# Gated graph message passing with scatters, convolutions and layer norms

A Trainium2 kernel in raw Bass, and a series of changes to it. Each change is traced through the code, then its result is given.

The kernel divides 200,000 edges into 1664 tiles of 128 by destination block, then runs several message passes over them in 208 pairs of four-tile halves. In the first pass SP loads edge features into `EA`, Pool gathers rows of `table0` into `G`, PE multiplies, DVE adds, Activation applies GELU and a gate, and PE and DVE sum the results into `AGG` with one-hot matrices `S`. A later pass scatters messages with accumulating DMAs into eight zeroed DRAM buffers `copy`, which SP reads back for summing. The node updates run over 25 chunks in software-pipelined loops built by `skewed`. Every order between engines and DMAs comes from explicit semaphore counts, several of which carry an initial credit.

## The inputs

The reference program's inputs, by name, type and shape:

~~~text
x: float32 [12500, 96]
src: int32 [200000]
dst: int32 [200000]
edge_attr_32: float32 [200000, 32]
edge_weight: float32 [200000]
L0_gnn_mW1: float32 [128, 96]
L0_gnn_mb1: float32 [96]
L0_gnn_mW2: float32 [96, 96]
L0_gnn_mb2: float32 [96]
L0_gnn_gW1: float32 [128, 96]
L0_gnn_gb1: float32 [96]
L0_gnn_gW2: float32 [96, 1]
L0_gnn_gb2: float32 [1]
L0_gnn_uW1: float32 [192, 96]
L0_gnn_ub1: float32 [96]
L0_gnn_uW2: float32 [96, 96]
L0_gnn_ub2: float32 [96]
L0_gnn_ln_g: float32 [96]
L0_gnn_ln_b: float32 [96]
L2_gnn_W1: float32 [96, 96]
L2_gnn_b1: float32 [96]
L2_gnn_W2: float32 [96, 96]
L2_gnn_b2: float32 [96]
L2_gnn_bn_gamma: float32 [96]
L2_gnn_bn_beta: float32 [96]
L2_gnn_bn_mean: float32 [96]
L2_gnn_bn_var: float32 [96]
L3_gnn_mlp_w: float32 [96, 192]
L3_gnn_mlp_b: float32 [96]
~~~

## The kernel

This version passes the check below. Parts that the changes do not touch are left out, as marked.

~~~python
import concourse.bass as bass
from concourse import mybir
from contextlib import ExitStack
N = 12500
F = 96
EF = 32
E = 200000
P = 128
EPS = 1e-5
NB = 100
NREAL = -(-N // P)
NPAD = NB * P
BINS = NREAL + 1
T0_SLOTS = 5
T0_ROUNDS = NB // (2 * T0_SLOTS)
BINS_DVE = BINS - (T0_SLOTS + 1) * T0_ROUNDS
BINS_ROUND = 3
COPIES = 8
TPM = 1568
EPAD = P * TPM
TILES = 1664
assert (E + 127 * NREAL) // P <= TILES and TILES % P == 0 and EPAD - E >= P and TPM % 8 == 0
TCH = TILES // P
TCOL = TILES + 8
HALF = 4
HALVES = TILES // HALF
PAIRS = HALVES // 2
STAGES = HALVES + 2
MW = 98
CH = 4
CHUNKS = NB // CH
def build(nc, a, out):
    f32, i32, bf16 = mybir.dt.float32, mybir.dt.int32, mybir.dt.bfloat16
    ALU = mybir.AluOpType
    ACT = mybir.ActivationFunctionType
    AX = mybir.AxisListType
    DVE = mybir.EngineType.DVE
    SPE = mybir.EngineType.SP
    ds = bass.ds
    ctx = ExitStack()
    with ctx:
        def sb(name, shape, dt=f32):
            return ctx.enter_context(nc.sbuf_tensor(name, shape, dt))
        def sem(name):
            return ctx.enter_context(nc.semaphore(name))
        table0 = nc.dram_tensor("table0", (NPAD, 2 * F), f32).ap()
        table = {i: nc.dram_tensor(f"table{i}", (NPAD, F), f32).ap() for i in (2, 3, 4)}
        copy = [nc.dram_tensor(f"copy{i}", (NPAD + P, F), f32).ap() for i in range(COPIES)]
        tile_dram = nc.dram_tensor("tile_dram", (2 * TCH, P), i32).ap()
        X = sb("X", [P, NB, F])
        AGG = sb("AGG", [P, NB, MW])
        BIG = sb("BIG", [P, NB * F])
        MD = sb("MD", [P, 3, TCOL])
        tile_row = sb("tile_row", [1, 2 * TILES], i32)
        G = sb("G", [P, 8, 2 * F])
        Z = sb("Z", [P, 8, 2 * F])
        H = sb("H", [P, 8, 2 * F + 1])
        M = sb("M", [P, 8, MW])
        S = sb("S", [P, 8, P])
        CT = sb("CT", [P, 8, P])
        EA = CT[0:EF, :, :]
        zeros = sb("zeros", [P, 960])
        prod = sb("prod", [P, HALF, F])
        idx_st = sb("idx_st", [P, 8], i32)
        glin = sb("glin", [P, 8])
        gth = sb("gth", [P, 8])
        gate = sb("gate", [P, 8])
        iota_row = sb("iota_row", [P, P])
        iota_i = sb("iota_i", [P, P], i32)
        tile_id = sb("tile_id", [P, TCH])
        tile_id_i = sb("tile_id_i", [P, TCH], i32)
        part_i = sb("part_i", [P, P], i32)
        ident = sb("ident", [P, P])
        earlier = sb("earlier", [P, P])
        ones = sb("ones", [P, P])
        cnt = sb("cnt", [P, BINS])
        minus_bin = sb("minus_bin", [P, P])
        row_f = sb("row_f", [P, 6, BINS])
        row_i = sb("row_i", [P, 2, BINS], i32)
# ... lines 80 to 92 left out
        WE = sb("WE", [EF, 2 * F])
# ... lines 94 to 113 left out
        AS = Gf[:, 0:CH * 97].rearrange("p (k f) -> p k f", k=CH)
        XS = Gf[:, 512:512 + CH * F].rearrange("p (k f) -> p k f", k=CH)
        AT = Zf[0:F + 1, 0:CH * P]
        XT = Zf[0:F + 1, 512:1024]
        GT = Zf[0:F, 1024:1536]
        UT = Hf[0:F + 1, 0:512]
        YT = Hf[0:F, 512:1024]
        DIAG = Zf[:, 0:8 * P].rearrange("p (t e) -> p t e", e=P)
        SAME = Hf[:, 0:8 * P].rearrange("p (t e) -> p t e", e=P)
        MSG = Gf[:, 0:8 * F].rearrange("p (t f) -> p t f", f=F)
# ... lines 124 to 128 left out
        ROWS = BIG[:, 0:3 * TCH * P].rearrange("p (k c e) -> p k c e", k=3, e=P)
        ROWI = BIG[:, 3 * TCH * P:5 * TCH * P].bitcast(i32).rearrange("p (k c e) -> p k c e", k=2, e=P)
        AC = AGG[:, :, :].rearrange("p b f -> p (b f)")[:, 0:NB * F].rearrange("p (b f) -> p b f", f=F)
        TX = BIG[:, :].rearrange("p (b f) -> p b f", f=F)
# ... lines 133 to 135 left out
        LOADS = 28
        PS = [ctx.enter_context(nc.psum_tensor(f"bank{i}", [P, 512], f32)) for i in range(8)]
# ... lines 138 to 216 left out
        def chain(eng, semaphore):
            count = [0]
            def step(ins):
                count[0] += 1
                ins.then_inc(semaphore, 1)
                eng.wait_ge(semaphore, count[0])
            return step
        def table_view(ap):
            return ap.rearrange("(p b) f -> p b f", p=P)
        def meta(k, t0, n):
            return MD[:, k, ds(t0, n)]
        def skewed(eng, total, parts):
            lags = max(lag for _, lag in parts)
            def round_(c):
                for part, lag in parts:
                    if not isinstance(c, int) or 0 <= c - lag < total:
                        part(c - lag)
            for c in range(lags):
                round_(c)
            with eng.Fori(lags, total) as c:
                round_(c)
            for c in range(total, total + lags):
                round_(c)
        def turn(p):
            return p if p == 0 else p - 1
        WEIGHTED = (False, True, False, False, True)
        @block.sync
        def _(sp):
            sp.dma_start(pm_dst, a["dst"].rearrange("(p t) -> p t", p=P)).then_inc(s_pm, 16)
            loads = [
                (W0[0:F, 0:F], a["gW1"][0:F, :]), (W0[0:F, F:2 * F], a["mW1"][0:F, :]),
# ... lines 248 to 252 left out
                (U1x[:, :], a["uW1"][0:F, :]), (U1g[:, :], a["uW1"][F:2 * F, :]),
                (U2[0:F, :], a["uW2"]), (U2[F:F + 1, :], a["ub2"].unsqueeze(0)),
                (lng[:, :], a["ln_g"].partition_broadcast(P)), (lnb[:, :], a["ln_b"].partition_broadcast(P)),
                (C1[:, :], a["W1"]), (C2[:, :], a["W2"]), (b2r[:, :], a["b2"].partition_broadcast(P)),
                (L3x[0:F, :], a["mlp_wT"][0:F, :]), (L3x[F:F + 1, :], a["mlp_b"].unsqueeze(0)),
                (L3g[:, :], a["mlp_wT"][F:2 * F, :]),
            ] + [(vec[:, i:i + 1], a[n].unsqueeze(1)) for i, n in enumerate(("ub1", "b1", "bn_gamma", "bn_beta", "bn_mean", "bn_var"))]
            for o, i in loads:
                sp.dma_start(o, i).then_inc(s_load, 16)
            assert len(loads) == LOADS
            with sp.Fori(0, T0_ROUNDS) as i:
                for j in range(T0_SLOTS):
                    sp.wait_ge(t0_mm, i * T0_SLOTS + j + 1)
                    sp.nop(nofuse=True)
                    sp.dma_start(T0X[j][0:F, :], a["xT"][:, ds(i * (T0_SLOTS * 2 * P) + j * 2 * P, 2 * P)]).then_inc(s_xt[j], 16)
            sp.dma_start(X[:, :, :], a["x"]).then_inc(s_x, 16)
            sp.wait_ge(trow_out, 1)
            sp.dma_start(tile_dram, tp_i[:, :]).then_inc(s_trow, 16)
            sp.wait_ge(s_trow, 16)
            sp.dma_start(tile_row[0:1, :], tile_dram.rearrange("(o c) p -> o (c p)", o=1)).then_inc(s_trow, 16)
            sp.wait_ge(s_trow, 32)
            with sp.Fori(0, PAIRS) as i:
                _, first = nc.values_load_multi_w_load_instructions(
                    tile_row[0:1, ds(i * 8 + TILES, 8)], engines=[SPE], min_val=0, max_val=EPAD - P,
                    skip_runtime_bounds_check_because="DVE clamps the first edge to EPAD - 128")
                for h in range(2):
                    sp.wait_ge(z_mm, i * 2 + h + 1)
                    sp.nop(nofuse=True)
                    for u in range(HALF):
                        sp.dma_start(EA[:, HALF * h + u, :], a["eaT"][:, ds(first[HALF * h + u], P)]).then_inc(s_ea[h], 16)
            sp.wait_ge(pass_done, 1)
            with sp.Fori(0, CHUNKS) as k:
                sp.wait_ge(p_u, k + 1)
                sp.nop(nofuse=True)
                sp.dma_start(XT[0:F, :], a["xT"][:, ds(k * (CH * P), CH * P)]).then_inc(s_xc, 16)
            for k in range(COPIES):
                sp.wait_ge(s_sc[k], 16 * PAIRS)
            for k in range(COPIES):
                if k >= 2:
                    sp.wait_ge(copy_added, k - 1)
                sp.dma_start((AC, TX)[k % 2], table_view(copy[k][0:NPAD, :])).then_inc(s_back[k % 2], 16)
            for p, on_chip in ((2, TX), (3, TX), (4, X[:, :, :])):
                sp.wait_ge(x_ready, p)
                sp.dma_start(table_view(table[p]), on_chip).then_inc(s_table, 16)
            sp.wait_ge(x_ready, 5)
            sp.dma_start(out, X[:, :, :]).then_inc(s_out, 16)
            sp.wait_ge(s_out, 16)
        @block.gpsimd
        def _(pool):
            pool.iota(iota_i[:, :], pattern=[[1, P]], base=0, channel_multiplier=0).then_inc(const_ready, 1)
            pool.iota(part_i[:, :], pattern=[[0, P]], base=0, channel_multiplier=1).then_inc(const_ready, 1)
            pool.iota(tile_id_i[:, :], pattern=[[P, TCH]], base=0, channel_multiplier=1).then_inc(const_ready, 1)
            pool.memset(ones[:, :], 1.0).then_inc(const_ready, 1)
            pool.memset(H[:, :, 2 * F:2 * F + 1], 1.0).then_inc(const_ready, 1)
            pool.memset(M[:, :, MW - 1:MW], 1.0).then_inc(const_ready, 1)
            pool.memset(zeros[:, :], 0.0).then_inc(const_ready, 1)
            pool.memset(AGG[:, :, :], 0.0).then_inc(const_ready, 1)
            pool.iota(spare_i[:, :], pattern=[[0, 1]], base=NPAD, channel_multiplier=1).then_inc(const_ready, 1)
            pool.memset(MD[:, :, TILES:TCOL], 0.0).then_inc(const_ready, 1)
            pool.memset(eps[:, :], EPS).then_inc(const_ready, 1)
            pool.memset(half[:, :], 0.5).then_inc(const_ready, 1)
            pool.wait_ge(tiles_known, 1)
            pool.nop(nofuse=True)
            for c in range(TCH):
                for k, n in enumerate(("src", "dst", "w")):
                    o = ROWS[:, k, c, :] if k == 2 else ROWS[:, k, c, :].bitcast(i32)
                    pool.indirect_dma_start(out=o, out_offset=None, in_=a[n].rearrange("(n a) -> n a", a=1),
                                            in_offset=bass.IndirectOffsetOnAxis(ap=tcol_i[:, c:c + 1], axis=0)).then_inc(s_rows, 16)
            def gathers(p, src_table, width):
                with pool.Fori(0, PAIRS) as i:
                    for h in range(2):
                        pool.wait_ge(idx_staged, i * 2 + (STAGES * turn(p) + h + 1))
                        if p == 0:
                            pool.wait_ge(z_added, i * 2 + h + 1)
                        else:
                            pool.wait_ge(seg_done, i * 2 + (HALVES * turn(p) + h + 1))
                        pool.nop(nofuse=True)
                        for u in range(HALF * h, HALF * h + HALF):
                            pool.indirect_dma_start(
                                out=G[:, u, 0:width], out_offset=None, in_=src_table,
                                in_offset=bass.IndirectOffsetOnAxis(ap=idx_st[:, u:u + 1], axis=0)).then_inc(s_g[p][h], 16)
            def stage_agg(first, width):
                def part(k):
                    pool.wait_ge(p_at, k + first + 1)
                    pool.tensor_copy(AS[:, :, 0:width], AGG[:, ds(k * CH, CH), 0:width]).then_inc(a_staged, 1)
                return part
            def stage_x(k):
                pool.wait_ge(p_xt, k + 1)
                pool.tensor_copy(XS[:, :, :], X[:, ds(k * CH, CH), :]).then_inc(x_staged, 1)
            for j in range(T0_SLOTS):
                pool.wait_ge(s_t0[j], 16 * T0_ROUNDS)
            pool.wait_ge(t0_mm, NB // 2 + T0_SLOTS)
            gathers(0, table0, 2 * F)
            pool.wait_ge(pass_done, 1)
            skewed(pool, CHUNKS, [(stage_agg(0, F + 1), 0)])
            pool.wait_ge(s_zero, 16 * 2 * COPIES)
            with pool.Fori(0, PAIRS) as i:
                for h in range(2):
                    pool.wait_ge(sc_idx, i * 2 + h + 1)
                    pool.wait_ge(msg_ev, i * 2 + h + 3)
                    pool.nop(nofuse=True)
                    for u in range(HALF * h, HALF * h + HALF):
                        pool.indirect_dma_start(
                            out=copy[u], out_offset=bass.IndirectOffsetOnAxis(ap=idx_st[:, u:u + 1], axis=0),
                            in_=MSG[:, u, :], in_offset=None, compute_op=ALU.add).then_inc(s_sc[u], 16)
            for p in (2, 3, 4):
                pool.wait_ge(x_ready, p)
                pool.memset(AGG[:, :, :], 0.0).then_inc(agg_zero, 1)
                pool.wait_ge(s_table, 16 * (p - 1))
                gathers(p, table[p], F)
                pool.wait_ge(pass_done, p)
# ... lines 364 to 368 left out
        def _(pe):
# ... lines 370 to 379 left out
            with pe.Fori(0, T0_ROUNDS) as i:
                for j in range(T0_SLOTS):
                    pe.wait_ge(s_xt[j], i * 16 + 16)
                    pe.wait_ge(t0_ev, i * T0_SLOTS + j + 1)
                    for k in range(2):
                        last = mm(t0_bank[j][:, k * 192:(k + 1) * 192], T0X[j][:, k * P:(k + 1) * P], W0[:, :], start=True, stop=True)
                    last.then_inc(t0_mm, 1)
            pe.wait_ge(cnt_ready, 1)
            pe.wait_ge(sgn_done, BINS - BINS_DVE + 1)
            mm(PS[6][:, 0:BINS], ones[:, :], cnt[:, :], start=True, stop=True).then_inc(tot_ready, 1)
            pe.wait_ge(tiles_known, 1)
            nc.tensor.transpose(PS[7][0:2 * TCH, 0:P], tcol[:, 0:2, :].rearrange("p a c -> p (a c)"), ident[:, :]).then_inc(tcol_t, 1)
            for c in range(TCH):
                pe.wait_ge(rows_f, 1)
# ... lines 394 to 398 left out
            def z_half(i, h):
                pe.wait_ge(s_ea[h], i * 64 + 64)
                pe.wait_ge(z_added, i * 2 + h + 1)
                for u in range(HALF):
                    last = mm(z_bank[h][u // 2][:, (u % 2) * 192:(u % 2) * 192 + 192], EA[:, HALF * h + u, :], WE[:, :], start=True, stop=True)
                last.then_inc(z_mm, 1)
            def seg_half(p, i, h, width):
                if p == 0:
                    pe.wait_ge(m_ready, i * 2 + h + 1)
                else:
                    pe.wait_ge(s_g[p][h], i * 64 + 64)
                pe.wait_ge(s_ready, i * 2 + (HALVES * turn(p) + h + 1))
                pe.wait_ge(agg_added, i * 8 + (TILES * turn(p) + 4 * h + 4))
                for u in range(HALF):
                    rhs = M[:, HALF * h + u, :] if p == 0 else G[:, HALF * h + u, 0:F]
                    last = mm(seg_bank[h][:, u * P:u * P + width], S[:, HALF * h + u, :], rhs, start=True, stop=True)
                last.then_inc(seg_done, 1)
            pe.wait_ge(md_ready, TCH)
            pe.wait_ge(t0_ev, NB // 2 + T0_SLOTS)
            z_half(0, 0)
            z_half(0, 1)
            with pe.Fori(0, PAIRS - 1) as i:
                z_half(i + 1, 0)
                seg_half(0, i, 0, MW)
                z_half(i + 1, 1)
                seg_half(0, i, 1, MW)
            seg_half(0, PAIRS - 1, 0, MW)
            seg_half(0, PAIRS - 1, 1, MW)
            def transpose_agg(first, width):
                def part(k):
                    pe.wait_ge(a_staged, k + first + 1)
                    pe.wait_ge(a_ev, k + first + 1)
                    for j in range(CH):
                        last = nc.tensor.transpose(PS[2][0:width, j * P:(j + 1) * P], AS[:, j, 0:width], ident[:, :])
                    last.then_inc(p_at, 1)
                return part
            def transpose_x(k):
                pe.wait_ge(x_staged, k + 1)
                pe.wait_ge(x_ev, k + 1)
                for j in range(CH):
                    last = nc.tensor.transpose(PS[3][0:F, j * P:(j + 1) * P], XS[:, j, :], ident[:, :])
                last.then_inc(p_xt, 1)
            def aggregated(k):
                pe.wait_ge(a_ev, k + 2)
                pe.wait_ge(g_ev, k + 1)
                mm(PS[4][0:F, :], W2a[:, :], AT, start=True, stop=True).then_inc(p_gt, 1)
            def update_hidden(k):
                pe.wait_ge(g_ev, k + 2)
                pe.wait_ge(s_xc, k * 16 + 16)
                pe.wait_ge(u_ev, k + 1)
                mm(PS[5][0:F, :], U1x[:, :], XT[0:F, :], start=True, stop=False)
                mm(PS[5][0:F, :], U1g[:, :], GT, start=False, stop=True).then_inc(p_u, 1)
            def update(k):
                pe.wait_ge(u_ev, k + 2)
                pe.wait_ge(h_done, k + 1)
                for j in range(CH):
                    last = mm(PS[6][:, j * F:(j + 1) * F], UT[:, j * P:(j + 1) * P], U2[:, :], start=True, stop=True)
                last.then_inc(p_up, 1)
            pe.wait_ge(ones_row, 2)
            skewed(pe, CHUNKS, [(update, 3), (update_hidden, 2), (aggregated, 1), (transpose_agg(0, F + 1), 0)])
            def spread(i, h):
                pe.wait_ge(diag_ready, i * 2 + h + 1)
                pe.wait_ge(same_ready, i * 2 + h + 1)
                for u in range(HALF * h, HALF * h + HALF):
                    last = mm(PS[h][:, (u % HALF) * P:(u % HALF + 1) * P], ones[:, :], DIAG[:, u, :], start=True, stop=True)
                last.then_inc(bc_done, 1)
            def messages(i, h, b):
                pe.wait_ge(same_ready, i * 2 + h + 3)
                pe.wait_ge(ct_ev, i * 2 + h + 1)
                for u in range(HALF * h, HALF * h + HALF):
                    last = mm(PS[2 + h][:, (u % HALF) * P:(u % HALF + 1) * P], S[:, u, :], SAME[:, u, :], start=True, stop=True)
                last.then_inc(ct_done, 1)
                pe.wait_ge(ct_ev, i * 2 + h + 3)
                pe.wait_ge(msg_ev, i * 2 + h + 1)
                for u in range(HALF * h, HALF * h + HALF):
                    last = mm(PS[4 + h][:, (u % HALF) * F:(u % HALF + 1) * F], CT[:, u, :],
                              X[:, ds(b[u], 1), :].rearrange("p b f -> p (b f)"), start=True, stop=True)
                last.then_inc(msg_done, 1)
            def tile_blocks(i):
                _, b = nc.values_load_multi_w_load_instructions(
                    tile_row[0:1, ds(i * 8, 8)], engines=[mybir.EngineType.PE], min_val=0, max_val=NREAL,
                    skip_runtime_bounds_check_because="the block of a tile is clamped to NREAL when it is computed")
                return b
# ... lines 482 to 493 left out
            def agg_pass(p):
                with pe.Fori(0, PAIRS) as i:
                    for h in range(2):
                        seg_half(p, i, h, F)
            agg_pass(2)
            def conv1(k):
                pe.wait_ge(a_ev, k + CHUNKS + 2)
                pe.wait_ge(z2_ev, k + 1)
                mm(PS[4][0:F, :], C1[:, :], AT[0:F, :], start=True, stop=True).then_inc(p_gt, 1)
            def conv2(k):
                pe.wait_ge(bn_ready, k + 2)
                pe.wait_ge(h_done, k + CHUNKS + 1)
                for j in range(CH):
                    last = mm(PS[6][:, j * F:(j + 1) * F], YT[:, j * P:(j + 1) * P], C2[:, :], start=True, stop=True)
                last.then_inc(p_up, 1)
# ... lines 509 to 511 left out
            def output(k):
                pe.wait_ge(a_ev, k + 2 * CHUNKS + 2)
                pe.wait_ge(x_ev, k + 2)
                pe.wait_ge(h_done, k + 2 * CHUNKS + 1)
                for j in range(CH):
                    mm(PS[6][:, j * F:(j + 1) * F], XT[:, j * P:(j + 1) * P], L3x[:, :], start=True, stop=False)
                    last = mm(PS[6][:, j * F:(j + 1) * F], AT[0:F, j * P:(j + 1) * P], L3g[:, :], start=False, stop=True)
                last.then_inc(p_up, 1)
            pe.wait_ge(ones_row, 3)
            skewed(pe, CHUNKS, [(output, 1), (transpose_agg(2 * CHUNKS, F), 0), (transpose_x, 0)])
        @block.scalar
        def _(act):
            step = chain(act, act_step)
            act_fn = nc.scalar.activation
            act.sem_inc(sgn_done, 1)
            act.sem_inc(a_ev, 1)
            act.sem_inc(ct_ev, 2)
            act.sem_inc(msg_ev, 2)
            act.sem_inc(u_ev, 1)
            act.sem_inc(z2_ev, 1)
            def count_below(b):
                act_fn(hjunk_act, hi_f, ACT.Sign, bias=minus_bin[:, ds(b + BINS_DVE, 1)],
                       accum_out=cnt[:, ds(b + BINS_DVE, 1)]).then_inc(sgn_done, 1)
            act.wait_ge(hi_ready, 1)
            with act.Fori(0, T0_ROUNDS) as i:
                for j in range(T0_SLOTS):
                    act.wait_ge(t0_ev, i * T0_SLOTS + j + T0_SLOTS + 1)
                    act.dma_start(table_view(table0)[:, ds(i * 2 * T0_SLOTS + 2 * j, 2), :].rearrange("p b f -> p (b f)"), T0S[j]).then_inc(s_t0[j], 16)
                    act.wait_ge(sgn_done, i * (T0_SLOTS + 1) + j + 1)
                    count_below(i * (T0_SLOTS + 1) + j)
                act.wait_ge(sgn_done, i * (T0_SLOTS + 1) + T0_SLOTS + 1)
                count_below(i * (T0_SLOTS + 1) + T0_SLOTS)
            act.wait_ge(const_ready, 12)
            step(act_fn(hgb2[:, :], gb2[:, :], ACT.Copy, scale=0.5))
            def stage(p, i, h):
                act.wait_ge(idx_staged, i * 2 + (STAGES * turn(p) + h)) if not (p == 0 and isinstance(i, int) and i == 0) else None
                act_fn(idx_st[:, HALF * h:HALF * h + HALF], meta(0, i * 8 + HALF * h, HALF), ACT.Copy).then_inc(idx_staged, 1)
            def gelu(i, h):
                act.wait_ge(z_added, i * 2 + h + 3)
                if not isinstance(i, int):
                    act.wait_ge(lin_ready, i * 2 + h - 1)
                    act.wait_ge(m_ready, i * 2 + h - 1)
                act_fn(H[:, HALF * h:HALF * h + HALF, 0:2 * F], Z[:, HALF * h:HALF * h + HALF, :], ACT.Gelu).then_inc(h_ready, 1)
            def gated(i, h):
                sl = slice(HALF * h, HALF * h + HALF)
                act.wait_ge(lin_ready, i * 2 + h + 1)
                act_fn(gth[:, sl], glin[:, sl], ACT.Tanh, bias=hgb2[:, :], scale=0.5).then_inc(th_ready, 1)
                act.wait_ge(th_ready, i * 2 + h + 1)
                act_fn(gate[:, sl], gth[:, sl], ACT.Identity, bias=half[:, :], scale=0.5).then_inc(gate_ready, 1)
                act.wait_ge(gate_ready, i * 2 + h + 1)
                act.wait_ge(seg_done, i * 2 + h + 1)
                for u in range(HALF * h, HALF * h + HALF):
                    last = act_fn(M[:, u, 0:F + 1], H[:, u, F:2 * F + 1], ACT.Copy, scale=gate[:, u:u + 1])
                last.then_inc(m_ready, 1)
            act.wait_ge(md_ready, TCH)
            stage(0, 0, 0)
            act.wait_ge(idx_staged, 1)
            act_fn(idx_st[:, HALF:2 * HALF], meta(0, HALF, HALF), ACT.Copy).then_inc(idx_staged, 1)
            gelu(0, 0)
            stage(0, 1, 0)
            gelu(0, 1)
            stage(0, 1, 1)
            gated(0, 0)
            for c in copy:
                act.dma_start(c[0:NPAD, :].rearrange("(p a b) f -> p a (b f)", p=P, a=10),
                              zeros[:, :].unsqueeze(1).to_broadcast([P, 10, 960])).then_inc(s_zero, 16)
                act.dma_start(c[NPAD:NPAD + P, :], zeros[:, 0:F]).then_inc(s_zero, 16)
            with act.Fori(1, PAIRS) as i:
                gelu(i, 0)
                stage(0, i + 1, 0)
                gated(i - 1, 1)
                gelu(i, 1)
                stage(0, i + 1, 1)
                gated(i, 0)
            gated(PAIRS - 1, 1)
            def agg_copy(first, rows, freed, freed_first):
                def part(k):
                    act.wait_ge(p_at, k + first + 2)
                    act.wait_ge(freed, k + freed_first + 1)
                    act_fn(AT[0:rows, :], PS[2][0:rows, :], ACT.Copy).then_inc(a_ev, 1)
                return part
            def update_gelu(k):
                act.wait_ge(p_u, k + 2)
                act.wait_ge(p_up, k + 1)
                act_fn(UT[0:F, :], PS[5][0:F, :], ACT.Gelu, bias=vec[:, 0:1]).then_inc(u_ev, 1)
            skewed(act, CHUNKS, [(update_gelu, 2), (agg_copy(0, F + 1, p_gt, 0), 0)])
            sqrts = [0]
            def sqrt(o, i, scale, bias):
                sqrts[0] += 1
                act.wait_ge(var_ready, sqrts[0])
                act_fn(o, i, ACT.Sqrt, bias=bias, scale=scale).then_inc(act_sqrt, 1)
            def ln_sqrt():
                sqrt(stat[:, 2, :], stat[:, 1, :], 1.0 / F, eps[:, :])
            ln_sqrt()
            ln_sqrt()
            def ct_copy(i, h):
                act.wait_ge(ct_done, i * 2 + h + 3)
                act.wait_ge(msg_done, i * 2 + h + 1)
                act_fn(CT[:, HALF * h:HALF * h + HALF, :], PS[2 + h][:, :].rearrange("p (t e) -> p t e", e=P), ACT.Copy).then_inc(ct_ev, 1)
            def msg_copy(i, h, again):
                act.wait_ge(msg_done, i * 2 + h + 3)
                if again:
                    for u in range(HALF * h, HALF * h + HALF):
                        act.wait_ge(s_sc[u], i * 16)
                act_fn(MSG[:, HALF * h:HALF * h + HALF, :], PS[4 + h][:, 0:HALF * F].rearrange("p (t f) -> p t f", f=F), ACT.Copy).then_inc(msg_ev, 1)
            act.wait_ge(x_ready, 1)
            for h in range(2):
# ... lines 619 to 624 left out
            def stagings(p):
                act.wait_ge(x_ready, p)
                for h in range(2):
                    act.wait_ge(idx_staged, STAGES * turn(p) + h)
                    act_fn(idx_st[:, HALF * h:HALF * h + HALF], meta(0, HALF * h, HALF), ACT.Copy).then_inc(idx_staged, 1)
                with act.Fori(0, PAIRS) as i:
                    for h in range(2):
                        act.wait_ge(s_g[p][h], i * 64 + 64)
                        stage(p, i + 1, h)
# ... lines 634 to 637 left out
            def conv1_bias(k):
                act.wait_ge(p_gt, k + CHUNKS + 2)
                act.wait_ge(lk_done, k + 1)
                act_fn(GT, PS[4][0:F, :], ACT.Identity, bias=vec[:, 1:2]).then_inc(z2_ev, 1)
            skewed(act, CHUNKS, [(conv1_bias, 1), (agg_copy(CHUNKS, F, p_gt, CHUNKS), 0)])
            stagings(3)
# ... lines 644 to 648 left out
        def _(dve):
# ... lines 650 to 657 left out
            dve.sem_inc(hist_step, 1)
            v.memset(Zf[F:F + 1, 0:T0_SLOTS * 2 * P], 1.0).then_inc(ones_row, 1)
            dve.wait_ge(const_ready, 12)
            step(v.tensor_copy(iota_row[:, :], iota_i[:, :]))
            step(v.tensor_copy(tile_id[:, :], tile_id_i[:, :]))
# ... lines 663 to 670 left out
            def count_bin(b):
                dve.wait_ge(hist_step, b + 1)
                v.tensor_scalar(hjunk, hi_f, iota_row[:, ds(b, 1)], None, ALU.is_equal, ALU.add,
                                accum_out=cnt[:, ds(b, 1)]).then_inc(hist_step, 1)
            def t0_copy(i, j, again):
                dve.wait_ge(t0_mm, i * T0_SLOTS + j + T0_SLOTS + 1)
                if again:
                    dve.wait_ge(s_t0[j], i * 16)
                v.tensor_copy(T0S[j], t0_bank[j][:, 0:4 * F]).then_inc(t0_ev, 1)
            for j in range(T0_SLOTS):
                t0_copy(0, j, False)
# ... lines 682 to 686 left out
            with dve.Fori(BINS_ROUND * (T0_ROUNDS - 1), BINS_DVE) as b:
                count_bin(b)
            dve.wait_ge(hist_step, BINS_DVE + 1)
            dve.engine_nop().then_inc(cnt_ready, 1)
            c, nt, ti, dg, one = (row_f[:, k, :] for k in range(5))
# ... lines 692 to 729 left out
            def blocks(col):
                _, b = nc.values_load_multi_w_load_instructions(
                    tile_row[0:1, ds(col, 8)], engines=[DVE], min_val=0, max_val=NREAL,
                    skip_runtime_bounds_check_because="the block of a tile is clamped to NREAL when it is computed")
                return b
            def one_hot(p, i, h, u):
                slot = HALF * h + u
                lo = meta(1, i * 8 + slot, 1)
                if WEIGHTED[p]:
                    ins = v.tensor_scalar(S[:, slot, :], iota_row[:, :], lo, meta(2, i * 8 + slot, 1), ALU.is_equal, ALU.mult)
                else:
                    ins = v.tensor_scalar(S[:, slot, :], iota_row[:, :], lo, None, ALU.is_equal)
                if u == HALF - 1:
                    ins.then_inc(s_ready, 1)
            def add(p, i, h, u, b, width):
                dve.wait_ge(agg_added, i * 8 + (TILES * turn(p) + HALF * h + u + 8))
                v.tensor_tensor(AGG[:, ds(b[HALF * h + u], 1), 0:width].rearrange("p b f -> p (b f)"),
                                AGG[:, ds(b[HALF * h + u], 1), 0:width].rearrange("p b f -> p (b f)"),
                                seg_bank[h][:, u * P:u * P + width], ALU.add).then_inc(agg_added, 1)
            def hots_and_adds(p, hot, add_, b, width):
                if hot:
                    dve.wait_ge(seg_done, hot[0] * 2 + (HALVES * turn(p) + hot[1] + 1))
                if add_:
                    dve.wait_ge(seg_done, add_[0] * 2 + (HALVES * turn(p) + add_[1] + 3))
                for u in range(HALF):
                    if add_:
                        add(p, add_[0], add_[1], u, b, width)
                    if hot:
                        one_hot(p, hot[0], hot[1], u)
            def z_add(i, h):
                dve.wait_ge(s_g[0][h], i * 64 + 64)
                dve.wait_ge(z_mm, i * 2 + h + 3)
                if not isinstance(i, int):
                    dve.wait_ge(h_ready, i * 2 + h - 1)
                for k in range(2):
                    sl = slice(HALF * h + 2 * k, HALF * h + 2 * k + 2)
                    last = v.tensor_tensor(Z[:, sl, :], G[:, sl, :], z_bank[h][k][:, 0:384].rearrange("p (t f) -> p t f", t=2), ALU.add)
                last.then_inc(z_added, 1)
            def gate_lin(i, h):
                dve.wait_ge(h_ready, i * 2 + h + 1)
                sl = slice(HALF * h, HALF * h + HALF)
                if not (isinstance(i, int) and i == 0 and h == 0):
                    dve.wait_ge(lin_ready, i * 2 + h)
                v.tensor_tensor(prod[:, :, :], H[:, sl, 0:F], gw2[:, :].unsqueeze(1).to_broadcast([P, HALF, F]), ALU.mult).then_inc(prod_ready, 1)
                dve.wait_ge(prod_ready, i * 2 + h + 1)
                v.reduce_sum(glin[:, sl], prod[:, :, :], axis=AX.X).then_inc(lin_ready, 1)
            z_add(0, 0)
            z_add(0, 1)
# ... lines 778 to 787 left out
            L = PAIRS - 1
# ... lines 789 to 792 left out
            dve.wait_ge(agg_added, TILES + 8)
            dve.wait_ge(m_ready, HALVES)
            v.memset(Hf[F:F + 1, 0:512], 1.0).then_inc(ones_row, 1)
            step(v.tensor_scalar(deg[:, :], AGG[:, :, MW - 1:MW].rearrange("p b f -> p (b f)"), 1.0, None, ALU.add))
            dve.engine_nop().then_inc(pass_done, 1)
            def aggregated_copy(k):
                dve.wait_ge(p_gt, k + 2)
                dve.wait_ge(p_u, k + 1)
                v.tensor_copy(GT, PS[4][0:F, :]).then_inc(g_ev, 1)
            def add_update(k):
                dve.wait_ge(p_up, k + 2)
                v.tensor_tensor(AGG[:, ds(k * CH, CH), 0:F], X[:, ds(k * CH, CH), :],
                                PS[6][:, 0:CH * F].rearrange("p (k f) -> p k f", k=CH), ALU.add).then_inc(h_done, 1)
            dve.wait_ge(s_x, 16)
            skewed(dve, CHUNKS, [(add_update, 3), (aggregated_copy, 1)])
            dve.wait_ge(h_done, CHUNKS + 1)
            sqrts = [0]
            def root():
                sqrts[0] += 1
                dve.engine_nop().then_inc(var_ready, 1)
                dve.wait_ge(act_sqrt, sqrts[0])
            def wide(x):
                return x.unsqueeze(2).to_broadcast([P, NB, F])
            def per_feature(x):
                return x.unsqueeze(1).to_broadcast([P, NB, F])
            def layernorm(Y, square, result=None):
                mean, var, std = stat[:, 0, :], stat[:, 1, :], stat[:, 2, :]
                step(v.reduce_sum(mean, Y, axis=AX.X))
                step(v.tensor_scalar(mean, mean, 1.0 / F, None, ALU.mult))
                step(v.tensor_tensor(Y, Y, wide(mean), ALU.subtract))
                step(v.tensor_tensor(square, Y, Y, ALU.mult))
                step(v.reduce_sum(var, square, axis=AX.X))
                root()
                step(v.reciprocal(std, std))
                step(v.tensor_tensor(Y if result is None else result, Y, wide(std), ALU.mult))
# ... lines 828 to 833 left out
            dve.engine_nop().then_inc(x_ready, 1)
            def hots_and_diags(i, h, again):
                if again:
                    dve.wait_ge(ct_done, i * 2 + h + 1)
                    dve.wait_ge(bc_done, i * 2 + h + 1)
                for u in range(HALF):
                    slot = HALF * h + u
                    last = v.tensor_scalar(DIAG[:, slot, :], ident[:, :], meta(0, i * 8 + slot, 1), None, ALU.mult)
                last.then_inc(diag_ready, 1)
                for u in range(HALF):
                    slot = HALF * h + u
                    last = v.tensor_scalar(S[:, slot, :], iota_row[:, :], meta(1, i * 8 + slot, 1), meta(2, i * 8 + slot, 1),
                                           ALU.is_equal, ALU.mult)
            def same_and_places(i, h, again):
                J = i * 2 + h
# ... lines 849 to 851 left out
                v.tensor_tensor(SAME[:, sl, :], PS[h][:, :].rearrange("p (t e) -> p t e", e=P),
                                meta(0, i * 8 + HALF * h, HALF).unsqueeze(2).to_broadcast([P, HALF, P]), ALU.is_equal).then_inc(same_ready, 1)
                dve.wait_ge(same_ready, J + 3)
                v.tensor_scalar(from_spare[:, sl], meta(0, i * 8 + HALF * h, HALF), spare[:, 0:1], None, ALU.subtract)
# ... lines 856 to 860 left out
                dve.wait_ge(rep_done, J + 1)
                v.scalar_tensor_tensor(first[:, sl], repeats[:, sl], 0.0, from_spare[:, sl], ALU.is_equal, ALU.mult).then_inc(first_done, 1)
                dve.wait_ge(first_done, J + 1)
                if again:
                    for u in range(HALF * h, HALF * h + HALF):
                        dve.wait_ge(s_sc[u], i * 16)
                v.tensor_scalar(idx_st[:, sl], first[:, sl], spare[:, 0:1], None, ALU.add).then_inc(sc_idx, 1)
            dve.wait_ge(idx_staged, STAGES)
            hots_and_diags(0, 0, False)
# ... lines 870 to 885 left out
            def tile_pass(p):
                dve.wait_ge(agg_zero, p - 1)
                hots_and_adds(p, (0, 0), None, None, F)
                with dve.Fori(0, PAIRS - 1) as i:
                    b = blocks(i * 8)
                    hots_and_adds(p, (i, 1), (i, 0), b, F)
                    hots_and_adds(p, (i + 1, 0), (i, 1), b, F)
                b = blocks((PAIRS - 1) * 8)
                hots_and_adds(p, (PAIRS - 1, 1), (PAIRS - 1, 0), b, F)
                hots_and_adds(p, None, (PAIRS - 1, 1), b, F)
                dve.wait_ge(agg_added, TILES * (turn(p) + 1) + 8)
# ... lines 897 to 910 left out
            def leaky_norm(k):
                dve.wait_ge(z2_ev, k + 2)
                dve.wait_ge(bn_ready, k + 1)
                v.scalar_tensor_tensor(XT[0:F, :], GT, 0.05, GT, ALU.mult, ALU.max).then_inc(lk_done, 1)
                dve.wait_ge(lk_done, k + 2)
                dve.wait_ge(p_up, k + CHUNKS + 1)
                v.tensor_scalar(YT, XT[0:F, :], vec[:, 6:7], vec[:, 7:8], ALU.mult, ALU.add).then_inc(bn_ready, 1)
            def conv2_scaled(k):
                dve.wait_ge(p_up, k + CHUNKS + 2)
                v.tensor_tensor(TX[:, ds(k * CH, CH), :], PS[6][:, 0:CH * F].rearrange("p (k f) -> p k f", k=CH),
                                dinv[:, ds(k * CH, CH)].unsqueeze(2).to_broadcast([P, CH, F]), ALU.mult).then_inc(h_done, 1)
            skewed(dve, CHUNKS, [(conv2_scaled, 2), (leaky_norm, 1)])
            dve.wait_ge(h_done, 2 * CHUNKS + 1)
# ... lines 924 to 935 left out
            def output_add(k):
                dve.wait_ge(p_up, k + 2 * CHUNKS + 2)
                v.tensor_tensor(AGG[:, ds(k * CH, CH), 0:F], X[:, ds(k * CH, CH), :],
                                PS[6][:, 0:CH * F].rearrange("p (k f) -> p k f", k=CH), ALU.add).then_inc(h_done, 1)
            def x_copy(k):
                dve.wait_ge(p_xt, k + 2)
                dve.wait_ge(p_up, k + 2 * CHUNKS + 1)
                v.tensor_copy(XT[0:F, :], PS[3][0:F, :]).then_inc(x_ev, 1)
            skewed(dve, CHUNKS, [(output_add, 1), (x_copy, 0)])
            dve.wait_ge(h_done, 3 * CHUNKS + 1)
            layernorm(Af, TX, Xa)
            dve.engine_nop().then_inc(x_ready, 1)
NAMES = {
# ... lines 949 to 955 left out
def kernel(**inputs):
# ... lines 957 to 959 left out
    def padded(v, fill):
        v = np.asarray(v)
        return np.concatenate([v, np.full((EPAD - E,), fill, v.dtype)])
# ... lines 963 to 977 left out
    for name, v in host.items():
        v = np.ascontiguousarray(v)
        arrays[f"in_{name}"] = v
        aps[name] = nc.dram_tensor(f"in_{name}", v.shape, mybir.dt.from_np(v.dtype), kind="ExternalInput").ap()
    out = nc.dram_tensor("out", (P, NB, F), mybir.dt.float32, kind="ExternalOutput").ap()
# ... lines 983 to 986 left out
~~~

## The check

Each version is built for the chip and then run in the instruction-level simulator with its race detector on. The run must end, and the outputs must be finite and agree with the reference within bounds. A version can fail by a data race (a PSUM bank conflict among them), a semaphore race, a deadlock, NaN or inf, wrong values, a read of memory that it has not written, or a refusal by the build. The simulator fills memory that was never written with NaN and refuses most reads of bytes that still belong to an earlier tile.

## Change 1, to the kernel above

~~~diff
--- before.py
+++ after.py
@@ -25,6 +25,9 @@
 HALF = 4
 HALVES = TILES // HALF
 PAIRS = HALVES // 2
+ZERO_ROWS = 4 * P
+COPY_ROWS = PAIRS // COPIES * ZERO_ROWS
+assert PAIRS % COPIES == 0 and COPY_ROWS >= NPAD + P
 STAGES = HALVES + 2
 MW = 98
 CH = 4
@@ -45,7 +48,7 @@
             return ctx.enter_context(nc.semaphore(name))
         table0 = nc.dram_tensor("table0", (NPAD, 2 * F), f32).ap()
         table = {i: nc.dram_tensor(f"table{i}", (NPAD, F), f32).ap() for i in (2, 3, 4)}
-        copy = [nc.dram_tensor(f"copy{i}", (NPAD + P, F), f32).ap() for i in range(COPIES)]
+        copy = [nc.dram_tensor(f"copy{i}", (COPY_ROWS, F), f32).ap() for i in range(COPIES)]
         tile_dram = nc.dram_tensor("tile_dram", (2 * TCH, P), i32).ap()
         X = sb("X", [P, NB, F])
         AGG = sb("AGG", [P, NB, MW])
@@ -59,7 +62,7 @@
         S = sb("S", [P, 8, P])
         CT = sb("CT", [P, 8, P])
         EA = CT[0:EF, :, :]
-        zeros = sb("zeros", [P, 960])
+        zeros = sb("zeros", [P, ZERO_ROWS // P * F])
         prod = sb("prod", [P, HALF, F])
         idx_st = sb("idx_st", [P, 8], i32)
         glin = sb("glin", [P, 8])
@@ -271,7 +274,8 @@
             sp.wait_ge(s_trow, 16)
             sp.dma_start(tile_row[0:1, :], tile_dram.rearrange("(o c) p -> o (c p)", o=1)).then_inc(s_trow, 16)
             sp.wait_ge(s_trow, 32)
-            with sp.Fori(0, PAIRS) as i:
+            sp.wait_ge(const_ready, 12)
+            def edge_features(i):
                 _, first = nc.values_load_multi_w_load_instructions(
                     tile_row[0:1, ds(i * 8 + TILES, 8)], engines=[SPE], min_val=0, max_val=EPAD - P,
                     skip_runtime_bounds_check_because="DVE clamps the first edge to EPAD - 128")
@@ -280,6 +284,10 @@
                     sp.nop(nofuse=True)
                     for u in range(HALF):
                         sp.dma_start(EA[:, HALF * h + u, :], a["eaT"][:, ds(first[HALF * h + u], P)]).then_inc(s_ea[h], 16)
+            for k in range(COPIES):
+                with sp.Fori(0, PAIRS // COPIES) as i:
+                    edge_features(i + k * (PAIRS // COPIES))
+                    sp.dma_start(copy[k][ds(i * ZERO_ROWS, ZERO_ROWS), :].rearrange("(p a) f -> p (a f)", p=P), zeros[:, :]).then_inc(s_zero, 16)
             sp.wait_ge(pass_done, 1)
             with sp.Fori(0, CHUNKS) as k:
                 sp.wait_ge(p_u, k + 1)
@@ -572,10 +580,6 @@
             gelu(0, 1)
             stage(0, 1, 1)
             gated(0, 0)
-            for c in copy:
-                act.dma_start(c[0:NPAD, :].rearrange("(p a b) f -> p a (b f)", p=P, a=10),
-                              zeros[:, :].unsqueeze(1).to_broadcast([P, 10, 960])).then_inc(s_zero, 16)
-                act.dma_start(c[NPAD:NPAD + P, :], zeros[:, 0:F]).then_inc(s_zero, 16)
             with act.Fori(1, PAIRS) as i:
                 gelu(i, 0)
                 stage(0, i + 1, 0)
~~~

The change moves the zero fill of the `copy` buffers from the Activation queue into SP's edge-feature loop, in `PAIRS` blocks of `ZERO_ROWS` rows, and enlarges each copy to `COPY_ROWS`. Two things are to be checked: whether the blocks written from `zeros` cover every row of `copy[k]` used later, and whether Pool's wait on `s_zero` covers every zeroing write before the first scatter.

`PAIRS` is 208 and `PAIRS // COPIES` is 26, so `edge_features` still visits pairs 0 to 207 in order, and each copy receives 26 blocks of 512 rows, 13312 in all. The readback takes rows below 12800, and the spare rows numbered from `base=NPAD` end at 12927. Every block is [128, 384], the shape of `zeros`, whose memset is one of the twelve increments in `const_ready`. All rows in use are covered.

Pool's 256 counts only 16 of the 208 DMAs, so this wait does not cover the rest. SP's queue does. Each block has 128 partitions and each later `XT` load has 96, so both use all 16 DMA engines. The Trainium skill's DMA page says an increment lands only after every earlier write from its engine. PE's last `update_hidden` waits for `s_xc` at 400, all 25 loads, hence after every block. `messages` follows on PE, `msg_copy` waits for `msg_done`, and the first scatter waits for `msg_ev` at 3, above its two credits.

Verdict: it passes the check.

Result: the version passed the check.

## Change 2, to the kernel above

~~~diff
--- before.py
+++ after.py
@@ -345,7 +345,7 @@
             gathers(0, table0, 2 * F)
             pool.wait_ge(pass_done, 1)
             skewed(pool, CHUNKS, [(stage_agg(0, F + 1), 0)])
-            pool.wait_ge(s_zero, 16 * 2 * COPIES)
+            pool.wait_ge(s_zero, 16 * PAIRS)
             with pool.Fori(0, PAIRS) as i:
                 for h in range(2):
                     pool.wait_ge(sc_idx, i * 2 + h + 1)
~~~

The change makes Pool wait for `s_zero` to reach `16 * PAIRS`, in place of `16 * 2 * COPIES`, before the scatter loop. Two things are to be checked: whether the DMAs that increment `s_zero` bring it to `16 * PAIRS`, and whether every row of each `copy` buffer is zeroed before the first accumulating scatter into it.

Activation's loop `for c in copy:` issues two DMAs for each of the eight buffers, and each adds 16 to `s_zero`. That is 8 x 2 x 16 = 256, and no other printed DMA names this semaphore. `PAIRS` is 208, so `16 * PAIRS` is 3328. Pool's wait stands before the scatter loop and can never be met.

The rows are all zeroed: the first DMA covers 128 x 10 x 10 = 12800 rows and the second the 128 spare rows from `NPAD`. At 256 every one of these writes has been counted, so the zeroing itself is complete while Pool still waits.

With Pool held, no scatter adds to any `s_sc[u]`. DVE's `same_and_places` and Activation's `msg_copy` ask for `s_sc[u]` at `i * 16`, which is 16 at `i = 1`, and both stop. PE's `spread` then lacks `diag_ready` from DVE. SP waits for `s_sc[0]` at 3328 before its readback. All five streams are parked, and none has a further increment of `s_zero` to give.

Verdict: it deadlocks.

Result: the version deadlocked.

~~~text
DeadlockException: Deadlock detected!
simulate(): machine quiescent with 5 timeline(s) still parked — deadlock:
  The program has branches, so an instruction said to be still to come may never run.
  Core 0: PL is stuck at I-459 (RegisterMove, just after kernel.py:337): s_zero (Sem168) is 256 and must be >= 3328. Everything found on this core that adds to it has run; ACT I-1658 (DMACopy, kernel.py:578) is the last in program order.
  Core 0: PE is stuck at I-1107 (EventSemaphore, just before kernel.py:463): diag_ready (Sem169) is 4 and must be >= 5. DVE I-2751 (TensorScalarPtr, kernel.py:841) adds 1 on each pass of its loop, and DVE is stuck in that loop at I-2834; 2 more instructions would add to it.
[cut]
~~~

## Change 3, on top of change 1

~~~diff
--- before.py
+++ after.py
@@ -353,7 +353,7 @@
             gathers(0, table0, 2 * F)
             pool.wait_ge(pass_done, 1)
             skewed(pool, CHUNKS, [(stage_agg(0, F + 1), 0)])
-            pool.wait_ge(s_zero, 16 * 2 * COPIES)
+            pool.wait_ge(s_zero, 16 * PAIRS)
             with pool.Fori(0, PAIRS) as i:
                 for h in range(2):
                     pool.wait_ge(sc_idx, i * 2 + h + 1)
~~~

The change raises the `s_zero` value that Pool waits for before the scatter loop from `16 * 2 * COPIES` to `16 * PAIRS`. Two things are to be checked: whether SP issues exactly `PAIRS` zeroing DMAs on `s_zero` without depending on Pool's scatters, and whether the new value implies that every row of `copy[k]` used later has been zeroed.

In the version it starts from, SP runs `for k in range(COPIES)` around a loop of 208 // 8 = 26 trips, with one DMA on `s_zero` per trip. That gives 208 DMAs of 16, or 3328, exactly `16 * PAIRS`. The waits inside are those of `edge_features`, the highest being `z_mm` at 416. PE issues 416 `z_half` calls in the first pass, fed by `gathers(0, table0, 2 * F)`, which stands before this wait in Pool's stream. SP's own waits on `s_sc` come after the loop, so no scatter is needed to reach 3328.

Since 3328 is the sum of every increment, it is reached only when all 208 DMAs have delivered all of theirs. The Trainium skill's DMA page has each engine's increment land after that engine's data, so all blocks are in DRAM by then. Their 26 x 512 = 13312 rows per copy start at row 0 and contain both the 12800 rows read back and the spare rows up to 12927. The scatters follow this wait in Pool's program.

Verdict: it passes the check.

Result: the version passed the check.

## Change 4, to the kernel above

~~~diff
--- before.py
+++ after.py
@@ -414,7 +414,7 @@
                     last = mm(seg_bank[h][:, u * P:u * P + width], S[:, HALF * h + u, :], rhs, start=True, stop=True)
                 last.then_inc(seg_done, 1)
             pe.wait_ge(md_ready, TCH)
-            pe.wait_ge(t0_ev, NB // 2 + T0_SLOTS)
+            pe.wait_ge(t0_ev, NB // 2 + 2)
             z_half(0, 0)
             z_half(0, 1)
             with pe.Fori(0, PAIRS - 1) as i:
@@ -432,19 +432,21 @@
                         last = nc.tensor.transpose(PS[2][0:width, j * P:(j + 1) * P], AS[:, j, 0:width], ident[:, :])
                     last.then_inc(p_at, 1)
                 return part
-            def transpose_x(k):
-                pe.wait_ge(x_staged, k + 1)
-                pe.wait_ge(x_ev, k + 1)
-                for j in range(CH):
-                    last = nc.tensor.transpose(PS[3][0:F, j * P:(j + 1) * P], XS[:, j, :], ident[:, :])
-                last.then_inc(p_xt, 1)
+            def transpose_x(first):
+                def part(k):
+                    pe.wait_ge(x_staged, k + first + 1)
+                    pe.wait_ge(x_ev, k + first + 1)
+                    for j in range(CH):
+                        last = nc.tensor.transpose(PS[3][0:F, j * P:(j + 1) * P], XS[:, j, :], ident[:, :])
+                    last.then_inc(p_xt, 1)
+                return part
             def aggregated(k):
                 pe.wait_ge(a_ev, k + 2)
                 pe.wait_ge(g_ev, k + 1)
                 mm(PS[4][0:F, :], W2a[:, :], AT, start=True, stop=True).then_inc(p_gt, 1)
             def update_hidden(k):
                 pe.wait_ge(g_ev, k + 2)
-                pe.wait_ge(s_xc, k * 16 + 16)
+                pe.wait_ge(x_ev, k + 2)
                 pe.wait_ge(u_ev, k + 1)
                 mm(PS[5][0:F, :], U1x[:, :], XT[0:F, :], start=True, stop=False)
                 mm(PS[5][0:F, :], U1g[:, :], GT, start=False, stop=True).then_inc(p_u, 1)
~~~

The change lowers PE's `t0_ev` wait before `z_half`, makes `transpose_x` a function that returns its part, and has `update_hidden` wait on `x_ev` instead of `s_xc`. Two things are to be checked: whether `transpose_x` as passed to `skewed` still issues the transposes that raise `p_xt`, and whether `x_ev` reaches `k + 2` during `update_hidden` and implies that `XT` is loaded.

The last PE loop still passes `(transpose_x, 0)` to `skewed`, which calls it as `part(c - lag)`. The call now only builds an inner function and returns it, so no transpose from `XS` is issued and `p_xt` gets none of their increments. The closing `x_copy` loop would lack them, but an earlier loop stops first.

`XT` is still loaded by SP's DMA, which signals `s_xc`; apart from a starting credit, `x_ev` is raised in the printed code only by `x_copy`, in DVE's final phase, and so says nothing of that load. The old waits, `k + 1` in `transpose_x` before `x_copy(k)` and `k + 2` in `output` after it, show that credit to be one, and `update_hidden(0)` asks for 2.

In `skewed` round 2, PE issues `update_hidden(0)` before `aggregated(1)`. It waits for `x_ev` at 2, so `p_gt` holds its credit and the increment of `aggregated(0)`, which is 2. DVE's `aggregated_copy(1)` waits for `p_gt` at 3, and `x_copy` lies far behind it in DVE's stream. PE waits for DVE and DVE for PE. The lower `t0_ev` threshold stops nothing.

Verdict: it deadlocks.

Result: the version deadlocked.

~~~text
DeadlockException: Deadlock detected!
simulate(): machine quiescent with 5 timeline(s) still parked — deadlock:
  Core 0: PE waits for DVE, DVE waits for PE.
  The program has branches, so an instruction said to be still to come may never run.
  Core 0: PE is stuck at I-935 (EventSemaphore, just before kernel.py:451): x_ev (Sem159) is 1 and must be >= 2. DVE I-4000 (TensorCopy, kernel.py:945) would add 1, but comes 510 instructions after I-2565, where DVE is stuck; 1 more instruction would add to it.
  Core 0: DVE is stuck at I-2565 (EventSemaphore, just before kernel.py:803): p_gt (Sem160) is 2 and must be >= 3. PE I-940 (Matmult, kernel.py:446) would add 1, but comes 4 instructions after I-935, where PE is stuck; 5 more instructions would add to it.
[cut]
~~~
